# A change to a kernel

A Trainium2 kernel in raw Bass. Each change is traced through the code before it is run; then its result is given, and at the end why.

## The inputs

From the reference program:

~~~python
kernel_name = 'mk_adaln_ffn_d4_seqx_r8_b45e89'
~~~

The reference program's inputs, by name, type and shape:

~~~text
x: float32 [4, 256, 256]
fside_BxSxS_0: float32 [4, 256, 256]
cond_512: float32 [4, 64]
L0_cond_w: float32 [256]
L0_cond_u: float32 [256]
L0_ffn_gate_w: float32 [32, 256]
L0_ffn_gate_bias: float32 [32]
L0_ffn_fc1_w: float32 [128, 256]
L0_ffn_fc2_w: float32 [256, 128]
L0_ffn_w1: float32 [32, 128, 128]
L0_ffn_w2: float32 [32, 128, 128]
L0_ffn_shared_up_w: float32 [512, 256]
L0_ffn_shared_down_w: float32 [256, 512]
L1_cond_w: float32 [256]
L1_cond_u: float32 [256]
L1_ffn_W1: float32 [1024, 256]
L1_ffn_B1: float32 [1024]
L1_ffn_W2: float32 [256, 1024]
L1_ffn_B2: float32 [256]
L2_cond_w: float32 [256]
L2_cond_u: float32 [256]
L2_ffn_gate_weight: float32 [8, 256]
L2_ffn_gate_up_proj: float32 [8, 1024, 256]
L2_ffn_down_proj: float32 [8, 256, 512]
L3_cond_w: float32 [256]
L3_cond_u: float32 [256]
L3_ffn_w1: float32 [1024, 256]
L3_ffn_w2: float32 [1024, 256]
L3_ffn_w3: float32 [256, 1024]
~~~

## The kernel

This version passes the check below. Parts that the changes do not touch are left out, as marked.

~~~python
from contextlib import ExitStack
import concourse.bass as bass
from concourse import mybir
F32 = mybir.dt.float32
F32R = mybir.dt.float32r
BF16 = mybir.dt.bfloat16
ALU = mybir.AluOpType
ACT = mybir.ActivationFunctionType
AX = mybir.AxisListType
P = 128
B, S, C = 4, 256, 256
TOK = B * S
NT = TOK // P
KC = C // P
NBLK = B * KC
HALF = TOK // 2
TH = NT // 2
LAT = INTER = 128
E0, G0 = 32, 4
EG = E0 // G0
SH = 512
HID = 1024
E2, I2 = 8, 512
ROUND = 12582912.0
Q = 127.0
ROUTED_SCALE = 2.5
def wait(eng, sem, value):
    if not isinstance(value, int) or value > 0:
        eng.wait_ge(sem, value)
def build(nc, x_d, kt_d, te_d, w_d, u_d, sm_d, gbias_d, down_d, fc2_d, w1_d, w2_d,
          q1_d, q1b_d, q2_d, q2b_d, rt_d, gu_d, dn_d, t1_d, t2_d, t3_d, out_d):
    with ExitStack() as ctx:
        sems = {}
        def sem(name):
            if name not in sems:
                sems[name] = ctx.enter_context(nc.semaphore(name))
            return sems[name]
# ... lines 38 to 50 left out
        GT = sb("GT", [P, 2, NBLK, S])
# ... lines 52 to 71 left out
        st = sb("st", [P, 12, NT])
# ... lines 73 to 115 left out
        xp = sb("xp", [P, 2, HID])
        gl = sb("gl", [P, 2, HID])
# ... lines 118 to 130 left out
        bank = [ctx.enter_context(nc.psum_tensor(f"bank{i}", [P, 512], F32)) for i in range(8)]
        def one(ap, spec, **kw):
            return ap.rearrange(spec, **kw)
        DONE = [NBLK, 3 * NBLK, 3 * NBLK, 4 * NBLK]
        block = ctx.enter_context(nc.Block())
        @block.sync
        def _(sp):
            for b in range(B):
                sp.dma_start(kT[:, 2 * b:2 * b + 2, :], kt_d[:, 2 * b:2 * b + 2, :]).then_inc(sem(f"kT_in{b}"), 16)
                if b == 0:
                    for dst, src in ((te, te_d), (wl, w_d), (ul, u_d)):
                        sp.dma_start(dst[:], src).then_inc(sem("small_in"), 16)
            for s in range(2):
                sp.dma_start(x[:, TH * s:TH * s + TH, :], x_d[:, TH * s:TH * s + TH, :]).then_inc(sem(f"x_in{s}"), 16)
            sp.dma_start(sm_raw[:], sm_d).then_inc(sem("sm_in"), 16)
            sp.dma_start(gbias[:], gbias_d).then_inc(sem("gbias_in"), 16)
            sp.dma_start(downw[:], down_d).then_inc(sem("down_in"), 16)
            sp.dma_start(fc2w[:], fc2_d).then_inc(sem("fc2_in"), 16)
            for dst, src in ((q1raw, q1_d), (q2raw, q2_d)):
                sp.dma_start(dst[:], src).then_inc(sem("q_in"), 16)
            for dst, src in ((b1bc, q1b_d), (b2bc, q2b_d)):
                sp.dma_start(dst[:], src).then_inc(sem("qb_in"), 16)
            def expert_weights(i, o):
                eg = 2 * i + o
                wait(sp, sem("w1_split"), eg - 1)
                sp.dma_start(w1raw[:, o, :], w1_d[:, eg, :]).then_inc(sem(f"w1_in{o}"), 16)
                wait(sp, sem("y_done"), 8 * eg - 8)
                sp.dma_start(w2raw[:, o, :, :], w2_d[:, eg, :, :]).then_inc(sem(f"w2_in{o}"), 16)
            expert_weights(0, 0)
            expert_weights(0, 1)
            with sp.Fori(1, EG // 2) as i:
                expert_weights(i, 0)
                expert_weights(i, 1)
            sp.wait_ge(sem("x1_ready"), 4)
            sp.dma_start(rtraw[:], rt_d).then_inc(sem("rt_in"), 16)
            def glu_weights(e):
                wait(sp, sem("gu_split"), e)
                sp.dma_start(guraw[:], gu_d[bass.ds(e, 1), :, :, :].rearrange("o p k n -> p (o k) n")
                             ).then_inc(sem("gu_in"), 16)
                wait(sp, sem("dn_split"), e)
                sp.dma_start(dnraw[:], dn_d[bass.ds(e, 1), :, :, :].rearrange("o p k n -> p (o k) n")
                             ).then_inc(sem("dn_in"), 16)
            glu_weights(0)
            sp.wait_ge(sem("x2_ready"), NT)
            for m, src in enumerate((t1_d, t2_d, t3_d)):
                wait(sp, sem("t_quant"), m)
                sp.dma_start(traw[:], src).then_inc(sem("t_in"), 16)
            with sp.Fori(1, E2) as e:
                glu_weights(e)
            for t in range(NT):
                sp.wait_ge(sem("x4_ready"), t + 1)
                sp.dma_start(out_d[:, t, :], x[:, t, :]).then_inc(sem("out_done"), 16)
            sp.wait_ge(sem("out_done"), 16 * NT)
        @block.gpsimd
        def _(pool):
            def wait_alone(name, value):
                wait(pool, sem(name), value)
                if not isinstance(value, int):
                    pool.sem_inc(sem("pool_waited"), 1)
            pool.memset(ident[:], 0.0).then_inc(sem("consts"), 1)
# ... lines 191 to 197 left out
            for low, n in ((low4, G0), (low8, E2)):
                pool.affine_select(out=low[:], in_=low[:], compare_op=ALU.is_gt, fill=0.0, base=0,
                                   pattern=[[1, n], [-1, n]], channel_multiplier=0).then_inc(sem("low_ready"), 1)
            def wkv_sums(n, blk, p):
                wait_alone("eu_ready", n + 1)
                pool.tensor_tensor(eu[:, p, 0, :], eu[:, p, 1, :], kT[:, blk, :], ALU.mult).then_inc(sem("euv_ready"), 1)
                wait_alone("scan_ready", n + 1)
                pool.tensor_tensor(fw[:, p, :, :], fw[:, p, :, :], bw[:, p, :, :], ALU.add).then_inc(sem("both_ready"), 1)
                wait_alone("euv_ready", n + 1)
                wait_alone("both_ready", n + 1)
                pool.tensor_tensor(fw[:, p, :, :], fw[:, p, :, :], eu[:, p, :, :], ALU.add).then_inc(sem("sums_ready"), 1)
# ... lines 209 to 220 left out
            def expert_steps(i, last):
                for o in range(4):
                    q = 4 * i + o
                    wkv_sums(NBLK + q, 2 * i + o // 2, o % 2)
                    if o % 2 and not last:
                        split_w1(i + 1, o // 2)
# ... lines 227 to 239 left out
            for t in range(NT):
                pool.wait_ge(sem("sig_ready"), 2 + t // TH + 1)
                pool.tensor_tensor(x[:, t, :], x[:, t, :], b2bc[:], ALU.add).then_inc(sem("xb_ready"), 1)
            def split_glu(e):
                wait_alone("gu_in", 16 * (e + 1))
                wait_alone("gu_done", 8 * e)
                for k in range(KC):
                    pool.tensor_scalar(guhi[:, k, :], guraw[:, k, :], 1.0, 0.0, ALU.mult, ALU.add).then_inc(sem("gu_high"), 1)
                for k in range(KC):
                    wait_alone("gu_high", 2 * e + k + 1)
                    ins = pool.tensor_tensor(gulo[:, k, :], guraw[:, k, :], guhi[:, k, :].bitcast(F32), ALU.subtract)
                ins.then_inc(sem("gu_split"), 1)
                wait_alone("dn_in", 16 * (e + 1))
                wait_alone("d_done", 8 * e)
                pool.tensor_scalar(dnhi[:], dnraw[:], 1.0, 0.0, ALU.mult, ALU.add).then_inc(sem("dn_high"), 1)
                wait_alone("dn_high", e + 1)
                pool.tensor_tensor(dnlo[:], dnraw[:], dnhi[:].bitcast(F32), ALU.subtract).then_inc(sem("dn_split"), 1)
            split_glu(0)
            for m in range(3):
                pool.wait_ge(sem("tsum_part"), m + 1)
                pool.partition_all_reduce(ws[:, 12 + m:13 + m], ws[:, 9 + m:10 + m], P,
                                          bass.bass_isa.ReduceOp.add).then_inc(sem("tsum_ready"), 1)
                pool.wait_ge(sem("tscale_ready"), m + 1)
                pool.tensor_scalar(traw[:], traw[:], ws[:, 18 + m:19 + m], ROUND, ALU.mult, ALU.add).then_inc(sem("t_step"), 1)
                pool.wait_ge(sem("t_step"), 2 * m + 1)
                pool.tensor_scalar(traw[:], traw[:], ROUND + 1.0, ROUND - 1.0, ALU.min, ALU.max).then_inc(sem("t_step"), 1)
                pool.wait_ge(sem("t_step"), 2 * m + 2)
                pool.tensor_scalar(tw[:, m, :], traw[:], -ROUND, 1.0, ALU.add, ALU.mult).then_inc(sem("t_quant"), 1)
            wkv_sums(3 * NBLK, 0, 0)
            def glu_step(e, p):
                split_glu(e)
                wkv_sums(3 * NBLK + e, e, p)
            glu_step(1, 1)
            with pool.Fori(1, E2 // 2) as i:
                glu_step(2 * i, 0)
                glu_step(2 * i + 1, 1)
            def rms_stats(mean_sq, root, absmax, out, sum_name, max_name, n, out_name):
                pool.wait_ge(sem(sum_name), n)
                pool.tensor_scalar(mean_sq, mean_sq, 1.0, 1e-6, ALU.mult, ALU.add).then_inc(sem("p3"), 1)
                p3[0] += 1
                pool.wait_ge(sem("p3"), p3[0])
                pool.tensor_tensor(root, mean_sq, half, ALU.pow).then_inc(sem("p3"), 1)
                p3[0] += 1
                pool.wait_ge(sem("p3"), p3[0])
                pool.wait_ge(sem(max_name), n)
                pool.tensor_tensor(out, absmax, root, ALU.mult).then_inc(sem(out_name), 1)
            p3 = [0]
            pool.memset(st[:, 11, :], -0.5).then_inc(sem("p3"), 1)
            p3[0] += 1
            pool.wait_ge(sem("p3"), p3[0])
# ... lines 290 to 297 left out
        def _(act):
            act.wait_ge(sem("small_in"), 48)
            act.activation(wl[:], wl[:], ACT.Exp).then_inc(sem("a0"), 1)
            act.wait_ge(sem("a0"), 1)
            act.activation(wl[:], wl[:], ACT.Exp, scale=-1.0).then_inc(sem("wl_ready"), 1)
            act.wait_ge(sem("te_sum"), 1)
            act.activation(tfb[:, 1, :], tfb[:, 0, :], ACT.Exp, scale=-1.0).then_inc(sem("te_exp"), 1)
            def wkv_exp(n, p):
                wait(act, sem("kup_ready"), n + 1)
                act.activation(eu[:, p, 1, :], eu[:, p, 1, :], ACT.Exp).then_inc(sem("eu_ready"), 1)
# ... lines 308 to 312 left out
            def sigmoid_x(l):
                for s in range(2):
                    if l == 0:
                        act.wait_ge(sem(f"x_in{s}"), 16)
                    elif l == 1:
                        act.wait_ge(sem("x1_ready"), 2 * s + 2)
                    elif l == 2:
                        act.wait_ge(sem("x2_ready"), TH * s + TH)
                    else:
                        act.wait_ge(sem("acc_ready"), 8 * (E2 - 1) + TH * s + TH)
                    act.activation(cond[:, TH * s:TH * s + TH, :], x[:, TH * s:TH * s + TH, :],
                                   ACT.Sigmoid).then_inc(sem("sig_ready"), 1)
            def cond_high(n0):
                for s in range(2):
                    for k in range(KC):
                        n = n0 + 2 * s + k
                        act.wait_ge(sem("cT_ready"), n + 1)
                        act.activation(cThi[:, k, HALF * s:HALF * s + HALF], bank[2 + n % 2][:], ACT.Copy
                                       ).then_inc(sem("cT_high"), 1)
# ... lines 332 to 344 left out
            def relu_scaled(q, o, j):
                eg = q // 2 if isinstance(q, int) else None
                t = TH * (o % 2) + j
                wait(act, sem("h0_ready"), 4 * q + j - 1)
                wait(act, sem("z_ready"), 4 * q + j + 1)
                act.wait_ge(sem("cw0_ready"), 1)
                for e in range(4):
                    ins = act.activation(rl[:, j % 2, e * P:e * P + P], bank[j][:, e * P:e * P + P], ACT.Relu,
                                         scale=cw0[:, t, bass.ds(4 * relu_scaled.eg + e, 1)])
                ins.then_inc(sem("r_ready"), 1)
            def hT_copy(q, e):
                wait(act, sem("y_done"), 4 * q + e - 1)
                wait(act, sem("t_ready"), 4 * q + e + 1)
                act.activation(hT[:, e % 2, :], bank[6 + e % 2][:], ACT.Copy).then_inc(sem("hT_ready"), 1)
            relu_scaled.eg = 0
            for j in range(4):
                relu_scaled(0, 0, j)
            def expert_steps(i, last):
                for o in range(4):
                    q = 4 * i + o
                    more = not (last and o == 3)
                    relu_scaled.eg = 2 * i + (o + 1) // 2
                    wkv_exp(NBLK + q, o % 2)
                    if more:
                        relu_scaled(q + 1, (o + 1) % 4, 0)
                        relu_scaled(q + 1, (o + 1) % 4, 1)
                    hT_copy(q, 0)
                    if more:
                        relu_scaled(q + 1, (o + 1) % 4, 2)
                    hT_copy(q, 1)
                    if more:
                        relu_scaled(q + 1, (o + 1) % 4, 3)
                    hT_copy(q, 2)
                    hT_copy(q, 3)
            expert_steps(0, False)
            with act.Fori(1, EG // 2 - 1) as i:
                expert_steps(i, False)
            expert_steps(EG // 2 - 1, True)
# ... lines 383 to 385 left out
            sigmoid_x(1)
            def l1_first(t):
                p = t % 2
                act.wait_ge(sem("q1t_ready"), t + 1)
                wait(act, sem("m1_ready"), t - 1)
                act.activation(qT[:, p, :, :], bank[4][:, 0:C], ACT.Copy, bias=-ROUND).then_inc(sem("q1T_ready"), 1)
            def l1_gelu(t):
                p = t % 2
                wait(act, sem("q2t_ready"), 2 * t - 2)
                act.wait_ge(sem("pre_ready"), t + 1)
                act.activation(gl[:, p, :], xp[:, p, :], ACT.Gelu_apprx_tanh).then_inc(sem("gelu_ready"), 1)
            def l1_second(t, tag=""):
                p = t % 2
                wait(act, sem("m2_ready" + tag), t - 1)
                for h in range(2):
                    act.wait_ge(sem("q2t_ready" + tag), 2 * t + h + 1)
                    act.activation(q2T[:, p, 4 * h:4 * h + 4, :], bank[5 + h][:], ACT.Copy, bias=-ROUND
                                   ).then_inc(sem("q2T_ready" + tag), 1)
            for t in range(-1, NT):
                if t + 1 < NT:
                    l1_first(t + 1)
                if t >= 0:
                    l1_second(t)
                if t + 1 < NT:
                    l1_gelu(t + 1)
            sigmoid_x(2)
            cond_high(4)
            act.wait_ge(sem("lsub_ready"), 1)
            act.activation(r2[:, 1, :, :], r2[:, 1, :, :], ACT.Exp).then_inc(sem("lexp_ready"), 1)
            def silu_gate(u, p):
                wait(act, sem("hh_ready"), u - 1)
                wait(act, sem("gu_done"), u + 1)
                act.activation(sl[:, p, :], bank[2 * p][:], ACT.Silu).then_inc(sem("sl_ready"), 1)
            def glu_step(e, p):
                wkv_exp(3 * NBLK + e, p)
                for j in range(8):
                    silu_gate(8 * e + j, j % 2)
            glu_step(0, 0)
            glu_step(1, 1)
            with act.Fori(1, E2 // 2) as i:
                glu_step(2 * i, 0)
                glu_step(2 * i + 1, 1)
            sigmoid_x(3)
            for t in range(NT):
                act.wait_ge(sem("cond_ready"), 12 + t // 2 + 1)
                ins = act.activation(xp[:, t // TH, C * (t % TH):C * (t % TH) + C], cond[:, t, :], ACT.Square, scale=C ** -0.5, accum_out=st[:, 4, t:t + 1])
            ins.then_inc(sem("c3_sq"), 1)
            def l3_first(t):
                p = t % 2
                act.wait_ge(sem("q1t3_ready"), t + 1)
                wait(act, sem("m13_ready"), t - 1)
                act.activation(qT[:, p, :, :], bank[4][:, 0:C], ACT.Copy, bias=-ROUND).then_inc(sem("q1T3_ready"), 1)
            def l3_silu(t):
                p = t % 2
                act.wait_ge(sem("m13_ready"), t + 1)
                wait(act, sem("h3_ready"), t - 1)
                for h in range(2):
                    ins = act.activation(xp[:, p, 512 * h:512 * h + 512], bank[h][:], ACT.Silu, scale=st[:, 9, t:t + 1])
                ins.then_inc(sem("silu3_ready"), 1)
            def l3_square(t):
                p = t % 2
                act.wait_ge(sem("h3_ready"), t + 1)
                wait(act, sem("h3_sq"), t)
                wait(act, sem("q23_ready"), t - 1)
                act.activation(junk[:], gl[:, p, :], ACT.Square, scale=HID ** -0.5, accum_out=pt[:, 4, p:p + 1]
                               ).then_inc(sem("h3_sq"), 1)
            for t in range(-1, NT):
                if t + 1 < NT:
                    l3_first(t + 1)
                if t >= 0:
                    l1_second(t, "3")
                if t + 1 < NT:
                    l3_silu(t + 1)
                    l3_square(t + 1)
        @block.vector
        def _(dve):
            count = [0]
            def chain(ins):
                count[0] += 1
                ins.then_inc(sem("dve_step"), 1)
                dve.wait_ge(sem("dve_step"), count[0])
            dve.wait_ge(sem("small_in"), 48)
            dve.tensor_reduce(tfb[:, 0, :], te[:], AX.X, ALU.add).then_inc(sem("te_sum"), 1)
            def side_exp(b):
                dve.wait_ge(sem(f"kT_in{b}"), 16)
                dve.tensor_scalar(ekk[:, 2 * b:2 * b + 2, 1, :], kT[:, 2 * b:2 * b + 2, :], 30.0, None, ALU.min
                                  ).then_inc(sem("kmin_ready"), 1)
            side_exp(0)
# ... lines 474 to 487 left out
            def col(ap, i):
                return ap[:, i:i + 1] if isinstance(i, int) else ap[:, bass.ds(i, 1)]
            def wkv_kup(n, l, blk, p):
                wait(dve, sem("sums_ready"), n - 1)
                dve.tensor_scalar(eu[:, p, 1, :], kT[:, blk, :], col(ubf, NBLK * l + blk), 30.0, ALU.add, ALU.min
                                  ).then_inc(sem("kup_ready"), 1)
                dve.tensor_copy(ekb[:, p, :, :], ekk[:, blk, :, :]).then_inc(sem("ekb_ready"), 1)
            def wkv_scan(n, l, blk, p, part):
                d = part % 2
                if part == 0:
                    wait(dve, sem("G_ready"), n - 1)
                if part < 2:
                    dve.tensor_tensor_scan(fw[:, p, d, :], col(decf, NBLK * l + blk).to_broadcast([P, S]),
                                           ekk[:, blk, d, :], 0.0, ALU.mult, ALU.add)
                else:
                    wait(dve, sem("ekb_ready"), n + 1)
                    ins = dve.tensor_tensor_scan(bw[:, p, d, S - 2::-1], ekb[:, p, d, S - 1:0:-1],
                                                 col(decf, NBLK * l + blk).to_broadcast([P, S - 1]), 0.0, ALU.add, ALU.mult)
                    if part == 3:
                        ins.then_inc(sem("scan_ready"), 1)
            def wkv_gain(n, l, blk, p):
                wait(dve, sem("sums_ready"), n + 1)
                dve.tensor_scalar(fw[:, p, 1, :], fw[:, p, 1, :], 1e-8, None, ALU.max).then_inc(sem("den_ready"), 1)
                wait(dve, sem("den_ready"), n + 1)
                dve.reciprocal(fw[:, p, 1, :], fw[:, p, 1, :]).then_inc(sem("rden_ready"), 1)
                wait(dve, sem("rden_ready"), n + 1)
                dve.scalar_tensor_tensor(out=GT[:, l % 2, blk, :], in0=fw[:, p, 0, :], scalar=col(gf, blk),
                                         in1=fw[:, p, 1, :], op0=ALU.mult, op1=ALU.mult).then_inc(sem("G_ready"), 1)
# ... lines 516 to 529 left out
            def make_cond(l):
                for b in range(B):
                    m = 4 * l + b
                    dve.wait_ge(sem("G_turned"), m + 1)
                    dve.wait_ge(sem("sig_ready"), 2 * l + b // 2 + 1)
                    dve.tensor_tensor(cond[:, 2 * b:2 * b + 2, :], bank[b % 2][:].rearrange("p (t c) -> p t c", t=2),
                                      cond[:, 2 * b:2 * b + 2, :], ALU.mult).then_inc(sem("cond_ready"), 1)
# ... lines 537 to 568 left out
            def r(i, n=NT * E0):
                return rt[:, i, 0:n]
            def g8(i, w=8):
                return rt[:, i, 0:NT * G0 * w].rearrange("p (t w) -> p t w", w=w)
# ... lines 573 to 595 left out
            def over8(i):
                return rt[:, i, 0:NT * G0].rearrange("p (t o) -> p t o", o=1).to_broadcast([P, NT * G0, 8])
# ... lines 598 to 624 left out
            def expert_h(q, o, j):
                wait(dve, sem("r_ready"), 4 * q + j + 1)
                dve.scalar_tensor_tensor(out=hx[:, o % 2, j, :], in0=bank[j][:], scalar=0.0, in1=rl[:, j % 2, :],
                                         op0=ALU.max, op1=ALU.mult).then_inc(sem("h0_ready"), 1)
# ... lines 629 to 631 left out
            def expert_steps(i, last):
                for o in range(4):
                    q = 4 * i + o
                    n, l, blk, p = NBLK + q, 1 + o % 2, 2 * i + o // 2, o % 2
                    wkv_kup(n, l, blk, p)
                    for j in range(4):
                        if j < 2:
                            wkv_scan(n, l, blk, p, 2 * j)
                            wkv_scan(n, l, blk, p, 2 * j + 1)
                        if not (last and o == 3):
                            expert_h(q + 1, o + 1, j)
                    wkv_gain(n, l, blk, p)
            expert_steps(0, False)
            with dve.Fori(1, EG // 2 - 1) as i:
                expert_steps(i, False)
            expert_steps(EG // 2 - 1, True)
            dve.wait_ge(sem("wmax_ready"), 1)
            chain(dve.reciprocal(ws[:, 4:6], ws[:, 2:4]))
            dve.tensor_scalar(ws[:, 6:8], ws[:, 4:6], Q, None, ALU.mult).then_inc(sem("wscale_ready"), 1)
            dve.wait_ge(sem("wscale_ready"), 1)
            chain(dve.tensor_scalar(ws[:, 4:6], ws[:, 2:4], 1.0 / (Q * Q), None, ALU.mult))
            for v in range(4):
                dve.wait_ge(sem("fo_ready"), v + 1)
# ... lines 655 to 661 left out
            chain(dve.tensor_scalar(st[:, 3, :], st[:, 0, :], ws[:, 4:5], None, ALU.mult))
            def quant_rows(t, scale, ready, free):
                p = t % 2
                wait(dve, sem(free), t - 1)
                dve.tensor_scalar(qf[:, p, :], cond[:, t, :], scale[:, t:t + 1], ROUND, ALU.mult, ALU.add
                                  ).then_inc(sem(ready), 1)
            def l1_pre(t):
                p = t % 2
                dve.wait_ge(sem("m1_ready"), t + 1)
                wait(dve, sem("gelu_ready"), t - 1)
                for h in range(2):
                    ins = dve.scalar_tensor_tensor(out=xp[:, p, 512 * h:512 * h + 512], in0=bank[2 * p + h][:],
                                                   scalar=st[:, 3, t:t + 1], in1=b1bc[:, 512 * h:512 * h + 512],
                                                   op0=ALU.mult, op1=ALU.add)
                ins.then_inc(sem("pre_ready"), 1)
            def l1_quant(t):
                p = t % 2
                dve.wait_ge(sem("gelu_ready"), t + 1)
                chain(dve.tensor_reduce(pt[:, 0, p:p + 1], gl[:, p, :], AX.X, ALU.max, apply_absolute_value=True))
                chain(dve.reciprocal(pt[:, 1, p:p + 1], pt[:, 0, p:p + 1]))
                dve.tensor_scalar(pt[:, 3, p:p + 1], pt[:, 0, p:p + 1], ws[:, 5:6], None, ALU.mult)
                chain(dve.tensor_scalar(pt[:, 2, p:p + 1], pt[:, 1, p:p + 1], Q, None, ALU.mult))
                dve.tensor_scalar(gl[:, p, :], gl[:, p, :], pt[:, 2, p:p + 1], ROUND, ALU.mult, ALU.add
                                  ).then_inc(sem("q2_ready"), 1)
            def l1_out(t):
                dve.wait_ge(sem("m2_ready"), t + 1)
                dve.wait_ge(sem("xb_ready"), t + 1)
                dve.scalar_tensor_tensor(out=x[:, t, :], in0=bank[7][:, 0:C], scalar=pt[:, 3, t % 2:t % 2 + 1],
                                         in1=x[:, t, :], op0=ALU.mult, op1=ALU.add).then_inc(sem("x2_ready"), 1)
            dve.wait_ge(sem("qb_in"), 32)
            quant_rows(0, st[:, 2, :], "q1_ready", "q1t_ready")
            for t in range(-1, NT + 1):
                if t + 2 < NT:
                    quant_rows(t + 2, st[:, 2, :], "q1_ready", "q1t_ready")
                if t + 1 < NT:
                    l1_pre(t + 1)
                if t >= 1:
                    l1_out(t - 1)
                if 0 <= t < NT:
                    l1_quant(t)
            make_cond(2)
            dve.wait_ge(sem("rt_in"), 16)
            chain(dve.tensor_copy(rthi[:], rtraw[:]))
            dve.tensor_tensor(rtlo[:], rtraw[:], rthi[:].bitcast(F32), ALU.subtract).then_inc(sem("rt_split"), 1)
            cond_low(4)
            lg = bank[4][:, 0:NT * E2].rearrange("p (t e) -> p t e", e=E2)
            def per_token(i):
                return r2[:, i, :, 0:1].to_broadcast([P, NT, E2])
            dve.wait_ge(sem("logit_ready"), 1)
            chain(dve.tensor_reduce(r2[:, 0, :, 0:1], lg, AX.X, ALU.max))
# ... lines 712 to 715 left out
            chain(dve.tensor_tensor(r2[:, 4, :, :], r2[:, 1, :, :], per_token(3), ALU.mult))
            sq = [r2c[:, i, :, :].rearrange("p t (g h) -> p t g h", g=E2) for i in range(2)]
            ranks(r2[:, 4, :, :], low8, E2, sq[0], sq[1], r2[:, 5, :, :])
            chain(dve.tensor_scalar(r2[:, 5, :, :], r2[:, 5, :, :], 2.0, None, ALU.is_lt))
            chain(dve.tensor_tensor(r2[:, 6, :, :], r2[:, 5, :, :], r2[:, 4, :, :], ALU.mult))
            chain(dve.tensor_reduce(r2[:, 7, :, 0:1], r2[:, 6, :, :], AX.X, ALU.add))
            chain(dve.reciprocal(r2[:, 8, :, 0:1], r2[:, 7, :, 0:1]))
            chain(dve.tensor_tensor(cw2[:], r2[:, 6, :, :], per_token(8), ALU.mult))
            for m in range(3):
                dve.wait_ge(sem("t_in"), 16 * m + 16)
                dve.tensor_reduce(ws[:, 9 + m:10 + m], traw[:], AX.X, ALU.add, apply_absolute_value=True).then_inc(sem("tsum_part"), 1)
                dve.wait_ge(sem("tsum_ready"), m + 1)
                chain(dve.tensor_scalar(ws[:, 15 + m:16 + m], ws[:, 12 + m:13 + m], 1.0 / (C * HID), 1e-5, ALU.mult, ALU.max))
                dve.reciprocal(ws[:, 18 + m:19 + m], ws[:, 15 + m:16 + m]).then_inc(sem("tscale_ready"), 1)
            def glu_h(e, s, j):
# ... lines 731 to 739 left out
            cw2f = cw2[:].rearrange("p t e -> p (t e)")
            def glu_step(e, p):
                n = 3 * NBLK + e
                wkv_kup(n, 3, e, p)
                for s in range(2):
                    for j in range(4):
                        glu_h(e, s, j)
                        if j % 2:
                            wkv_scan(n, 3, e, p, 2 * s + j // 2)
                wkv_gain(n, 3, e, p)
                for t in range(NT):
                    v = 8 * e + t
                    wait(dve, sem("d_done"), v + 1)
                    dve.scalar_tensor_tensor(out=x[:, t, :], in0=bank[4 + t % 4][:, 0:C], scalar=col(cw2f, E2 * t + e),
                                             in1=x[:, t, :], op0=ALU.mult, op1=ALU.add).then_inc(sem("acc_ready"), 1)
            glu_step(0, 0)
            glu_step(1, 1)
            with dve.Fori(1, E2 // 2) as i:
                glu_step(2 * i, 0)
                glu_step(2 * i + 1, 1)
            make_cond(3)
            dve.wait_ge(sem("cond_ready"), 16)
            dve.tensor_reduce(st[:, 6, :], cond[:], AX.X, ALU.max, apply_absolute_value=True).then_inc(sem("c3_max"), 1)
            dve.tensor_scalar(ws[:, 21:24], ws[:, 15:18], 1.0 / Q, None, ALU.mult)
            dve.wait_ge(sem("c3_stat"), 1)
            chain(dve.tensor_scalar(st[:, 7, :], st[:, 7, :], 1e-5, None, ALU.max))
            chain(dve.reciprocal(st[:, 8, :], st[:, 7, :]))
            chain(dve.tensor_tensor(st[:, 8, :], st[:, 8, :], st[:, 5, :], ALU.mult))
            dve.tensor_scalar(st[:, 8, :], st[:, 8, :], Q, None, ALU.mult)
            dve.tensor_scalar(st[:, 9, :], st[:, 7, :], ws[:, 21:22], None, ALU.mult)
            chain(dve.tensor_scalar(st[:, 10, :], st[:, 7, :], ws[:, 22:23], None, ALU.mult))
            def l3_h(t):
                p = t % 2
                dve.wait_ge(sem("silu3_ready"), t + 1)
                wait(dve, sem("q2t_ready3"), 2 * t - 2)
                for h in range(2):
                    ins = dve.scalar_tensor_tensor(out=gl[:, p, 512 * h:512 * h + 512], in0=bank[2 + h][:],
                                                   scalar=st[:, 10, t:t + 1], in1=xp[:, p, 512 * h:512 * h + 512],
                                                   op0=ALU.mult, op1=ALU.mult)
                ins.then_inc(sem("h3_ready"), 1)
            def l3_max(t):
                p = t % 2
                dve.wait_ge(sem("h3_ready"), t + 1)
                dve.tensor_reduce(pt[:, 6, p:p + 1], gl[:, p, :], AX.X, ALU.max, apply_absolute_value=True
                                  ).then_inc(sem("h3_max"), 1)
            def l3_quant(t):
                p = t % 2
                dve.wait_ge(sem("h3_stat"), t + 1)
                chain(dve.tensor_scalar(pt[:, 0, p:p + 1], pt[:, 7, p:p + 1], 1e-5, None, ALU.max))
                chain(dve.reciprocal(pt[:, 1, p:p + 1], pt[:, 0, p:p + 1]))
                dve.tensor_scalar(pt[:, 3, p:p + 1], pt[:, 0, p:p + 1], ws[:, 23:24], None, ALU.mult)
                chain(dve.tensor_scalar(pt[:, 2, p:p + 1], pt[:, 1, p:p + 1], pt[:, 5, p:p + 1], Q, ALU.mult, ALU.mult))
                dve.tensor_scalar(gl[:, p, :], gl[:, p, :], pt[:, 2, p:p + 1], ROUND, ALU.mult, ALU.add
                                  ).then_inc(sem("q23_ready"), 1)
            def l3_out(t):
                dve.wait_ge(sem("m2_ready3"), t + 1)
                dve.scalar_tensor_tensor(out=x[:, t, :], in0=bank[7][:, 0:C], scalar=pt[:, 3, t % 2:t % 2 + 1],
                                         in1=x[:, t, :], op0=ALU.mult, op1=ALU.add).then_inc(sem("x4_ready"), 1)
            quant_rows(0, st[:, 8, :], "q13_ready", "q1t3_ready")
            for t in range(-1, NT + 1):
                if t + 2 < NT:
                    quant_rows(t + 2, st[:, 8, :], "q13_ready", "q1t3_ready")
                if t >= 1:
                    l3_out(t - 1)
                if 0 <= t < NT:
                    l3_quant(t)
                if t + 1 < NT:
                    l3_h(t + 1)
                    l3_max(t + 1)
        @block.tensor
        def _(pe):
            def mm3(out, lhs, rhs, start, stop):
                pe.matmul(out, lhs[0], rhs[0], start=start, stop=False)
                pe.matmul(out, lhs[0], rhs[1], start=False, stop=False)
                return pe.matmul(out, lhs[1], rhs[0], start=False, stop=stop)
            def turn_gain(l):
                for b in range(B):
                    m = 4 * l + b
                    pe.wait_ge(sem("G_ready"), 2 * b + 2 if l == 0 else DONE[l])
                    wait(pe, sem("cond_ready"), m - 1)
                    for u in range(2):
                        for k in range(KC):
                            ins = pe.transpose(bank[b % 2][:, u * C + k * P:u * C + k * P + P],
                                               GT[:, l % 2, 2 * b + k, u * P:u * P + P], ident[:])
                    ins.then_inc(sem("G_turned"), 1)
# ... lines 825 to 833 left out
            def cT(k, a, b):
                return cThi[:, k, a:b], cTlo[:, k, a:b]
# ... lines 836 to 904 left out
            def expert_steps(i, last):
                for o in range(4):
                    q = 4 * i + o
                    z = (lambda j: None) if last and o == 3 else (lambda j: expert_z(q + 1, i, o + 1, j))
                    z(0)
                    z(1)
                    expert_turn(q, o, 0)
                    z(2)
                    expert_turn(q, o, 1)
                    expert_y(q, i, o, 0)
                    z(3)
                    expert_turn(q, o, 2)
                    expert_y(q, i, o, 1)
                    expert_turn(q, o, 3)
                    expert_y(q, i, o, 2)
                    expert_y(q, i, o, 3)
# ... lines 921 to 934 left out
                                        start=True, stop=True)
                    ins.then_inc(sem("fo_ready"), 1)
            turn_gain_1 = turn_gain
            pe.wait_ge(sem("x1_ready"), 2)
            turn_gain_1(1)
            pe.wait_ge(sem("q_quant"), 2)
            def first(t, tag, quant, free, quants, weights, banks):
                p = t % 2
                pe.wait_ge(sem(quant), t + 1)
                wait(pe, sem("q1T" + tag + "_ready"), t)
                for k in range(KC):
                    ins = pe.transpose(bank[4][:, k * P:k * P + P], qf[:, p, k * P:k * P + P], ident[:])
                ins.then_inc(sem("q1t" + tag + "_ready"), 1)
                pe.wait_ge(sem("q1T" + tag + "_ready"), t + 1)
                wait(pe, sem(free[0]), t + free[1])
                for b, w in zip(banks(p), weights):
                    for k in range(KC):
                        ins = pe.matmul(bank[b][:], qT[:, p, k, :], w(k), start=(k == 0), stop=(k == KC - 1))
                ins.then_inc(sem("m1" + tag + "_ready"), 1)
            def second(t, tag, quant, out_ready, weight):
                p = t % 2
                pe.wait_ge(sem(quant), t + 1)
                for h in range(2):
                    wait(pe, sem("q2T_ready" + tag), 2 * t - 1 + h)
                    for j in range(4):
                        c = 4 * h + j
                        ins = pe.transpose(bank[5 + h][:, j * P:j * P + P], gl[:, p, c * P:c * P + P], ident[:])
                    ins.then_inc(sem("q2t_ready" + tag), 1)
                wait(pe, sem(out_ready), t)
                for c in range(8):
                    if c % 4 == 0:
                        pe.wait_ge(sem("q2T_ready" + tag), 2 * t + c // 4 + 1)
                    ins = pe.matmul(bank[7][:, 0:C], q2T[:, p, c, :], weight(c), start=(c == 0), stop=(c == 7))
                ins.then_inc(sem("m2_ready" + tag), 1)
            w_first = [lambda k, h=h: q1w[:, k, 512 * h:512 * h + 512] for h in range(2)]
            pe.wait_ge(sem("cond_ready"), 8)
            for t in range(-1, NT):
                if t + 1 < NT:
                    first(t + 1, "", "q1_ready", ("pre_ready", -1), None, w_first, lambda p: (2 * p, 2 * p + 1))
                if t >= 0:
                    second(t, "", "q2_ready", "x2_ready", lambda c: q2w[:, c, :])
            turn_gain(2)
            turn_cond(2, 4)
            pe.wait_ge(sem("rt_split"), 1)
            pe.wait_ge(sem("cT_low"), 8)
            for t in range(NT):
                for k in range(KC):
                    ins = mm3(bank[4][:, t * E2:t * E2 + E2], cT(k, t * P, t * P + P), (rthi[:, k, :], rtlo[:, k, :]),
                              k == 0, k == KC - 1)
            ins.then_inc(sem("logit_ready"), 1)
            def glu_step(e):
                pe.wait_ge(sem("gu_split"), e + 1)
                for s in range(2):
                    for j in range(4):
                        u, p = 8 * e + 4 * s + j, j % 2
                        wait(pe, sem("hh_ready"), u - 1)
                        for up in range(2):
                            for k in range(KC):
                                w = slice(up * I2 + j * P, up * I2 + j * P + P)
                                ins = mm3(bank[2 * p + up][:], (guhi[:, k, w], gulo[:, k, w]),
                                          cT(k, HALF * s, HALF * s + HALF), k == 0, k == KC - 1)
                        ins.then_inc(sem("gu_done"), 1)
                pe.wait_ge(sem("dn_split"), e + 1)
                for s in range(2):
                    wait(pe, sem("hlo_ready"), 8 * e + 4 * s + 4)
                    for t in range(TH):
                        v = 8 * e + 4 * s + t
                        wait(pe, sem("acc_ready"), v - 3)
                        for j in range(4):
                            ins = mm3(bank[4 + t][:, 0:C], (hhi[:, s, j, t * P:t * P + P], hlo[:, s, j, t * P:t * P + P]),
                                      (dnhi[:, j, :], dnlo[:, j, :]), j == 0, j == 3)
                        ins.then_inc(sem("d_done"), 1)
            pe.wait_ge(sem("lexp_ready"), 1)
            glu_step(0)
            with pe.Fori(1, E2) as e:
                glu_step(e)
            turn_gain(3)
            pe.wait_ge(sem("t_quant"), 3)
            pe.wait_ge(sem("cond_ready"), 16)
            w_first = [lambda k, m=m, h=h: tw[:, m, HID * k + 512 * h:HID * k + 512 * h + 512]
                       for m in range(2) for h in range(2)]
            for t in range(-1, NT):
                if t + 1 < NT:
                    first(t + 1, "3", "q13_ready", ("h3_ready", 0), None, w_first, lambda p: (0, 1, 2, 3))
                if t >= 0:
                    second(t, "3", "q23_ready", "x4_ready", lambda c: tw[:, 2, C * c:C * c + C])
def kernel(x, fside_BxSxS_0, cond_512, L0_cond_w, L0_cond_u, L0_ffn_gate_w, L0_ffn_gate_bias, L0_ffn_fc1_w,
           L0_ffn_fc2_w, L0_ffn_w1, L0_ffn_w2, L0_ffn_shared_up_w, L0_ffn_shared_down_w, L1_cond_w, L1_cond_u,
           L1_ffn_W1, L1_ffn_B1, L1_ffn_W2, L1_ffn_B2, L2_cond_w, L2_cond_u, L2_ffn_gate_weight,
           L2_ffn_gate_up_proj, L2_ffn_down_proj, L3_cond_w, L3_cond_u, L3_ffn_w1, L3_ffn_w2, L3_ffn_w3):
    import numpy as np
    import concourse.bacc as bacc
    from concourse.bass_utils import run_bass_kernel_spmd
    def rows(w, inner):
        w = np.asarray(w).T
        return w.reshape(inner // P, P, w.shape[1]).transpose(1, 0, 2)
    def spread(v):
        v = np.asarray(v).reshape(1, -1)
        return np.broadcast_to(v, (P, v.shape[1]))
    def channels(*vs):
        return np.stack([np.asarray(v).reshape(KC, P).T for v in vs], axis=1)
# ... lines 1036 to 1039 left out
    ins = {
        "x": xs.reshape(NT, P, C).transpose(1, 0, 2),
        "kt": np.asarray(fside_BxSxS_0).reshape(B, S, KC, P).transpose(3, 0, 2, 1).reshape(P, NBLK, S),
        "te": spread(cond_512).reshape(P, B, 64),
        "w": channels(L0_cond_w, L1_cond_w, L2_cond_w, L3_cond_w),
        "u": channels(L0_cond_u, L1_cond_u, L2_cond_u, L3_cond_u),
# ... lines 1046 to 1060 left out
    for name, a in ins.items():
        a = np.ascontiguousarray(a)
        arrays["in_" + name] = a
        args.append(nc.dram_tensor("in_" + name, a.shape, mybir.dt.from_np(a.dtype), kind="ExternalInput").ap())
    out = nc.dram_tensor("out_x", (P, NT, C), F32, kind="ExternalOutput").ap()
# ... lines 1066 to 1069 left out
~~~

## The check

Each version is built for the chip and then run in the instruction-level simulator with its race detector on. The run must end, and the outputs must be finite and agree with the reference within bounds. A version can fail by a data race, a semaphore race, a deadlock, NaN or inf, wrong values, a read of memory that it has not written, or a refusal by the build. The simulator fills memory that was never written with NaN and refuses most reads of bytes that still belong to an earlier tile. The race detector takes semaphore waits and drains, with what follows from them, as order. Queue order serves between TensorE's matmuls and transposes, except in the row-tile case below; on another engine it does not order a compute instruction's write after an earlier compute instruction's read, whatever the distance. It also counts as data races, when nothing orders them, two engines on one PSUM bank and 32-partition quadrant, reads included; two matmuls from different row tiles of one tiling mode into one bank and quadrant; and two Pool instructions in which different Q7 cores both read or both write the same 16 partitions, the cores being counted from each operand's start partition. A wait on an engine's compute instruction covers its earlier compute instructions. Most reads of SBUF or PSUM bytes last written under another tensor's name are refused, padding included.

## Change 1, to the kernel above

~~~diff
--- before.py
+++ after.py
@@ -255,7 +255,7 @@
                 wait_alone("dn_high", e + 1)
                 pool.tensor_tensor(dnlo[:], dnraw[:], dnhi[:].bitcast(F32), ALU.subtract).then_inc(sem("dn_split"), 1)
             split_glu(0)
-            for m in range(3):
+            def ternary(m):
                 pool.wait_ge(sem("tsum_part"), m + 1)
                 pool.partition_all_reduce(ws[:, 12 + m:13 + m], ws[:, 9 + m:10 + m], P,
                                           bass.bass_isa.ReduceOp.add).then_inc(sem("tsum_ready"), 1)
@@ -269,8 +269,15 @@
             def glu_step(e, p):
                 split_glu(e)
                 wkv_sums(3 * NBLK + e, e, p)
-            glu_step(1, 1)
-            with pool.Fori(1, E2 // 2) as i:
+            split_glu(1)
+            ternary(0)
+            ternary(1)
+            wkv_sums(3 * NBLK + 1, 1, 1)
+            split_glu(2)
+            ternary(2)
+            wkv_sums(3 * NBLK + 2, 2, 0)
+            glu_step(3, 1)
+            with pool.Fori(2, E2 // 2) as i:
                 glu_step(2 * i, 0)
                 glu_step(2 * i + 1, 1)
             def rms_stats(mean_sq, root, absmax, out, sum_name, max_name, n, out_name):
@@ -364,11 +371,11 @@
                     q = 4 * i + o
                     more = not (last and o == 3)
                     relu_scaled.eg = 2 * i + (o + 1) // 2
-                    wkv_exp(NBLK + q, o % 2)
                     if more:
                         relu_scaled(q + 1, (o + 1) % 4, 0)
                         relu_scaled(q + 1, (o + 1) % 4, 1)
                     hT_copy(q, 0)
+                    wkv_exp(NBLK + q, o % 2)
                     if more:
                         relu_scaled(q + 1, (o + 1) % 4, 2)
                     hT_copy(q, 1)
@@ -401,13 +408,13 @@
                     act.wait_ge(sem("q2t_ready" + tag), 2 * t + h + 1)
                     act.activation(q2T[:, p, 4 * h:4 * h + 4, :], bank[5 + h][:], ACT.Copy, bias=-ROUND
                                    ).then_inc(sem("q2T_ready" + tag), 1)
-            for t in range(-1, NT):
-                if t + 1 < NT:
-                    l1_first(t + 1)
+            for t in range(-2, NT):
+                if t + 2 < NT:
+                    l1_first(t + 2)
+                if 0 <= t + 1 < NT:
+                    l1_gelu(t + 1)
                 if t >= 0:
                     l1_second(t)
-                if t + 1 < NT:
-                    l1_gelu(t + 1)
             sigmoid_x(2)
             cond_high(4)
             act.wait_ge(sem("lsub_ready"), 1)
@@ -433,30 +440,31 @@
             def l3_first(t):
                 p = t % 2
                 act.wait_ge(sem("q1t3_ready"), t + 1)
-                wait(act, sem("m13_ready"), t - 1)
+                wait(act, sem("m13_ready"), 2 * t - 2)
                 act.activation(qT[:, p, :, :], bank[4][:, 0:C], ACT.Copy, bias=-ROUND).then_inc(sem("q1T3_ready"), 1)
             def l3_silu(t):
                 p = t % 2
-                act.wait_ge(sem("m13_ready"), t + 1)
-                wait(act, sem("h3_ready"), t - 1)
                 for h in range(2):
-                    ins = act.activation(xp[:, p, 512 * h:512 * h + 512], bank[h][:], ACT.Silu, scale=st[:, 9, t:t + 1])
-                ins.then_inc(sem("silu3_ready"), 1)
+                    act.wait_ge(sem("m13_ready"), 2 * t + h + 1)
+                    wait(act, sem("h3_ready"), 2 * t + h - 3)
+                    act.activation(xp[:, p, 512 * h:512 * h + 512], bank[h][:], ACT.Silu, scale=st[:, 9, t:t + 1]
+                                   ).then_inc(sem("silu3_ready"), 1)
             def l3_square(t):
                 p = t % 2
-                act.wait_ge(sem("h3_ready"), t + 1)
+                act.wait_ge(sem("h3_ready"), 2 * t + 2)
                 wait(act, sem("h3_sq"), t)
                 wait(act, sem("q23_ready"), t - 1)
                 act.activation(junk[:], gl[:, p, :], ACT.Square, scale=HID ** -0.5, accum_out=pt[:, 4, p:p + 1]
                                ).then_inc(sem("h3_sq"), 1)
-            for t in range(-1, NT):
-                if t + 1 < NT:
-                    l3_first(t + 1)
+            for t in range(-2, NT):
+                if 0 <= t + 1 < NT:
+                    l3_silu(t + 1)
+                if t + 2 < NT:
+                    l3_first(t + 2)
+                if 0 <= t + 1 < NT:
+                    l3_square(t + 1)
                 if t >= 0:
                     l1_second(t, "3")
-                if t + 1 < NT:
-                    l3_silu(t + 1)
-                    l3_square(t + 1)
         @block.vector
         def _(dve):
             count = [0]
@@ -635,12 +643,12 @@
                     n, l, blk, p = NBLK + q, 1 + o % 2, 2 * i + o // 2, o % 2
                     wkv_kup(n, l, blk, p)
                     for j in range(4):
-                        if j < 2:
-                            wkv_scan(n, l, blk, p, 2 * j)
-                            wkv_scan(n, l, blk, p, 2 * j + 1)
                         if not (last and o == 3):
                             expert_h(q + 1, o + 1, j)
-                    wkv_gain(n, l, blk, p)
+                        wkv_scan(n, l, blk, p, j)
+                        if j == 2 and o:
+                            wkv_gain(n - 1, 1 + (o - 1) % 2, 2 * i + (o - 1) // 2, 1 - p)
+                wkv_gain(n, l, blk, p)
             expert_steps(0, False)
             with dve.Fori(1, EG // 2 - 1) as i:
                 expert_steps(i, False)
@@ -689,16 +697,15 @@
                 dve.scalar_tensor_tensor(out=x[:, t, :], in0=bank[7][:, 0:C], scalar=pt[:, 3, t % 2:t % 2 + 1],
                                          in1=x[:, t, :], op0=ALU.mult, op1=ALU.add).then_inc(sem("x2_ready"), 1)
             dve.wait_ge(sem("qb_in"), 32)
-            quant_rows(0, st[:, 2, :], "q1_ready", "q1t_ready")
-            for t in range(-1, NT + 1):
-                if t + 2 < NT:
-                    quant_rows(t + 2, st[:, 2, :], "q1_ready", "q1t_ready")
-                if t + 1 < NT:
+            for t in range(-3, NT + 1):
+                if t + 3 < NT:
+                    quant_rows(t + 3, st[:, 2, :], "q1_ready", "q1t_ready")
+                if 0 <= t + 1 < NT:
                     l1_pre(t + 1)
+                if 0 <= t < NT:
+                    l1_quant(t)
                 if t >= 1:
                     l1_out(t - 1)
-                if 0 <= t < NT:
-                    l1_quant(t)
             make_cond(2)
             dve.wait_ge(sem("rt_in"), 16)
             chain(dve.tensor_copy(rthi[:], rtraw[:]))
@@ -721,7 +728,7 @@
             chain(dve.tensor_reduce(r2[:, 7, :, 0:1], r2[:, 6, :, :], AX.X, ALU.add))
             chain(dve.reciprocal(r2[:, 8, :, 0:1], r2[:, 7, :, 0:1]))
             chain(dve.tensor_tensor(cw2[:], r2[:, 6, :, :], per_token(8), ALU.mult))
-            for m in range(3):
+            def ternary_scale(m):
                 dve.wait_ge(sem("t_in"), 16 * m + 16)
                 dve.tensor_reduce(ws[:, 9 + m:10 + m], traw[:], AX.X, ALU.add, apply_absolute_value=True).then_inc(sem("tsum_part"), 1)
                 dve.wait_ge(sem("tsum_ready"), m + 1)
@@ -753,7 +760,10 @@
                     dve.scalar_tensor_tensor(out=x[:, t, :], in0=bank[4 + t % 4][:, 0:C], scalar=col(cw2f, E2 * t + e),
                                              in1=x[:, t, :], op0=ALU.mult, op1=ALU.add).then_inc(sem("acc_ready"), 1)
             glu_step(0, 0)
+            ternary_scale(0)
+            ternary_scale(1)
             glu_step(1, 1)
+            ternary_scale(2)
             with dve.Fori(1, E2 // 2) as i:
                 glu_step(2 * i, 0)
                 glu_step(2 * i + 1, 1)
@@ -770,16 +780,15 @@
             chain(dve.tensor_scalar(st[:, 10, :], st[:, 7, :], ws[:, 22:23], None, ALU.mult))
             def l3_h(t):
                 p = t % 2
-                dve.wait_ge(sem("silu3_ready"), t + 1)
                 wait(dve, sem("q2t_ready3"), 2 * t - 2)
                 for h in range(2):
-                    ins = dve.scalar_tensor_tensor(out=gl[:, p, 512 * h:512 * h + 512], in0=bank[2 + h][:],
+                    dve.wait_ge(sem("silu3_ready"), 2 * t + h + 1)
+                    dve.scalar_tensor_tensor(out=gl[:, p, 512 * h:512 * h + 512], in0=bank[2 + h][:],
                                                    scalar=st[:, 10, t:t + 1], in1=xp[:, p, 512 * h:512 * h + 512],
-                                                   op0=ALU.mult, op1=ALU.mult)
-                ins.then_inc(sem("h3_ready"), 1)
+                                                   op0=ALU.mult, op1=ALU.mult).then_inc(sem("h3_ready"), 1)
             def l3_max(t):
                 p = t % 2
-                dve.wait_ge(sem("h3_ready"), t + 1)
+                dve.wait_ge(sem("h3_ready"), 2 * t + 2)
                 dve.tensor_reduce(pt[:, 6, p:p + 1], gl[:, p, :], AX.X, ALU.max, apply_absolute_value=True
                                   ).then_inc(sem("h3_max"), 1)
             def l3_quant(t):
@@ -795,17 +804,16 @@
                 dve.wait_ge(sem("m2_ready3"), t + 1)
                 dve.scalar_tensor_tensor(out=x[:, t, :], in0=bank[7][:, 0:C], scalar=pt[:, 3, t % 2:t % 2 + 1],
                                          in1=x[:, t, :], op0=ALU.mult, op1=ALU.add).then_inc(sem("x4_ready"), 1)
-            quant_rows(0, st[:, 8, :], "q13_ready", "q1t3_ready")
-            for t in range(-1, NT + 1):
-                if t + 2 < NT:
-                    quant_rows(t + 2, st[:, 8, :], "q13_ready", "q1t3_ready")
+            for t in range(-3, NT + 1):
+                if t + 3 < NT:
+                    quant_rows(t + 3, st[:, 8, :], "q13_ready", "q1t3_ready")
+                if 0 <= t + 1 < NT:
+                    l3_h(t + 1)
+                    l3_max(t + 1)
+                if 0 <= t < NT:
+                    l3_quant(t)
                 if t >= 1:
                     l3_out(t - 1)
-                if 0 <= t < NT:
-                    l3_quant(t)
-                if t + 1 < NT:
-                    l3_h(t + 1)
-                    l3_max(t + 1)
         @block.tensor
         def _(pe):
             def mm3(out, lhs, rhs, start, stop):
@@ -938,7 +946,7 @@
             pe.wait_ge(sem("x1_ready"), 2)
             turn_gain_1(1)
             pe.wait_ge(sem("q_quant"), 2)
-            def first(t, tag, quant, free, quants, weights, banks):
+            def first(t, tag, quant, weights, banks):
                 p = t % 2
                 pe.wait_ge(sem(quant), t + 1)
                 wait(pe, sem("q1T" + tag + "_ready"), t)
@@ -946,11 +954,15 @@
                     ins = pe.transpose(bank[4][:, k * P:k * P + P], qf[:, p, k * P:k * P + P], ident[:])
                 ins.then_inc(sem("q1t" + tag + "_ready"), 1)
                 pe.wait_ge(sem("q1T" + tag + "_ready"), t + 1)
-                wait(pe, sem(free[0]), t + free[1])
-                for b, w in zip(banks(p), weights):
+                if not tag:
+                    wait(pe, sem("pre_ready"), t - 1)
+                for n, (b, w) in enumerate(zip(banks(p), weights)):
+                    if tag and n % 2 == 0:
+                        wait(pe, sem("h3_ready"), 2 * t + n // 2 - 1)
                     for k in range(KC):
                         ins = pe.matmul(bank[b][:], qT[:, p, k, :], w(k), start=(k == 0), stop=(k == KC - 1))
-                ins.then_inc(sem("m1" + tag + "_ready"), 1)
+                    if n % 2:
+                        ins.then_inc(sem("m1" + tag + "_ready"), 1)
             def second(t, tag, quant, out_ready, weight):
                 p = t % 2
                 pe.wait_ge(sem(quant), t + 1)
@@ -968,9 +980,9 @@
                 ins.then_inc(sem("m2_ready" + tag), 1)
             w_first = [lambda k, h=h: q1w[:, k, 512 * h:512 * h + 512] for h in range(2)]
             pe.wait_ge(sem("cond_ready"), 8)
-            for t in range(-1, NT):
-                if t + 1 < NT:
-                    first(t + 1, "", "q1_ready", ("pre_ready", -1), None, w_first, lambda p: (2 * p, 2 * p + 1))
+            for t in range(-2, NT):
+                if t + 2 < NT:
+                    first(t + 2, "", "q1_ready", w_first, lambda p: (2 * p, 2 * p + 1))
                 if t >= 0:
                     second(t, "", "q2_ready", "x2_ready", lambda c: q2w[:, c, :])
             turn_gain(2)
@@ -1012,10 +1024,10 @@
             pe.wait_ge(sem("t_quant"), 3)
             pe.wait_ge(sem("cond_ready"), 16)
             w_first = [lambda k, m=m, h=h: tw[:, m, HID * k + 512 * h:HID * k + 512 * h + 512]
-                       for m in range(2) for h in range(2)]
-            for t in range(-1, NT):
-                if t + 1 < NT:
-                    first(t + 1, "3", "q13_ready", ("h3_ready", 0), None, w_first, lambda p: (0, 1, 2, 3))
+                       for h in range(2) for m in range(2)]
+            for t in range(-2, NT):
+                if t + 2 < NT:
+                    first(t + 2, "3", "q13_ready", w_first, lambda p: (0, 2, 1, 3))
                 if t >= 0:
                     second(t, "3", "q23_ready", "x4_ready", lambda c: tw[:, 2, C * c:C * c + C])
 def kernel(x, fside_BxSxS_0, cond_512, L0_cond_w, L0_cond_u, L0_ffn_gate_w, L0_ffn_gate_bias, L0_ffn_fc1_w,
~~~

### Trace

1. The hunks, in order:
- Pool: the `for m in range(3)` body becomes `def ternary(m)` (`traw`, `ws`, `tw`, `tsum_ready`, `t_step`, `t_quant`).
- Pool: `split_glu(1)`, `ternary(0)`, `ternary(1)`, sums 1, `split_glu(2)`, `ternary(2)`, sums 2, `glu_step(3, 1)`, then the loop from 2.
- ACT: `wkv_exp` moves behind `hT_copy(q, 0)`.
- ACT layer 1: `l1_first` runs two ahead and `l1_gelu` precedes `l1_second`.
- ACT layer 3: `m13_ready`, `h3_ready` and `silu3_ready` count halves.
- DVE: one scan part per j, and `wkv_gain` one block late.
- DVE layer 1: `quant_rows` runs three ahead and `l1_out` comes last.
- DVE: `ternary_scale(m)` is placed around `glu_step(1, 1)`.
- DVE layer 3: per-half `h3_ready` and a new order.
- PE: `first` is reworked, loops start at -2, and layer 3 banks go in order 0, 2, 1, 3.
No hunk touches the sync block.

2. Expert phase, DVE. Does the late gain lose its slot? At block n, part 0 waits `G_ready` >= n-1, so gains 0..n-2 are done and slot p (last used by n-2) is free. With o=1, n=9: parts 0, 1, 2 run, then gain 8 writes slot `1 - p` = 0 and waits `sums_ready` >= 9. For o=3, gain n-1 comes at j=2 and gain n after the loop, so four gains per trip are issued. The next trip's o=0 skips the late gain because the trailing one did it. Parts 0 and 1 write fw only, parts 2 and 3 bw; `scan_ready` rises at part 3, whose completion covers the earlier parts. The `wkv_kup` wait of `sums_ready` >= n-1 implies Pool saw `scan_ready` for n-2, so `ekb[p]` is also free. Closed on the printed lines.

3. Expert phase, ACT. Can `wkv_exp` behind `hT_copy(q, 0)` make a cycle? The exp of q now needs `t_ready` >= 4q+1, which PE raises in `expert_turn(q, o, 0)`; `hx` for q was written by `expert_h` in the previous step. DVE's gain n-1 needs only the exp of q-1, earlier on ACT. `relu_scaled(q+1, ..., 0)` and `(…, 1)` need `h0_ready` up to 4(q+1), the previous step's output. The waits of `expert_turn`, `expert_z` and `split_w1` are left out, but no printed line closes a cycle.

4. Layer 1. PE runs first(0), first(1), first(2), second(0), and so on. first(2) waits `pre_ready` >= 1, so banks 0 and 1 have been read by pre(0). `m1_ready` rises once per t, since n%2 is true only for n=1 of two weights. DVE runs quant_rows 0, 1, 2, pre 0, quant_rows 3, pre 1, l1_quant 0, then quant_rows 4, pre 2, l1_quant 1, out 0. quant_rows(3) waits `q1t_ready` >= 2, supplied by first(1). ACT runs first 0, first 1, gelu 0, first 2, gelu 1, second 0; gelu(2) waits `q2t_ready` >= 2, from second(0). Bank 4 is rewritten only after `q1T_ready` >= t. Does l1_quant(t) overwrite `pt[:, 3, p]` before out(t-2) has read it? out(t-2) is issued in trip t-1, and the chained steps in l1_quant(t) wait for later DVE instructions, which cover it. Last trip t=8: only out(7), waiting `m2_ready` >= 8, raised by second(7). Layer 1 closes.

5. Ternary weights against the GLU weights. Who supplies what `split_glu(1)` waits for? Its first line is `wait_alone("gu_in", 16 * (e + 1))`, so `gu_in` >= 32. The SP block is printed in full. It issues `glu_weights(0)`, giving `gu_in` = 16, then waits `x2_ready` >= NT, then runs:
`for m, src in enumerate((t1_d, t2_d, t3_d)): wait(sp, sem("t_quant"), m)`, each followed by a load of `traw`.
Only after this comes `with sp.Fori(1, E2) as e: glu_weights(e)`, whose first trip would bring `gu_in` to 32.
For m=0 there is no wait and `t_in` goes to 16. For m=1 SP waits `t_quant` >= 1.

6. Who raises `t_quant`? Only the last line of `ternary(m)`, on Pool. The new Pool order is `split_glu(0)`, `wkv_sums(24, 0, 0)`, `split_glu(1)`, `ternary(0)`. The context line `wkv_sums(3 * NBLK, 0, 0)` stands between the definition and the calls and supplies no `t_quant`.
State at the stop: `gu_in` = 16, `t_quant` = 0, `t_in` = 16. Pool stands at `gu_in` >= 32 before ternary(0); SP stands at `t_quant` >= 1 before glu_weights(1). Pool waits on SP and SP waits on Pool.
Could another queue issue a load that raises `gu_in`? The sole printed increment is in `glu_weights`, within the SP block, which has no second caller before the ternary loop. Both queues obey their program order in waiting, so no schedule gets past this.

7. The other engines then stall. DVE finishes `glu_step(0, 0)`, enters `ternary_scale(0)`, raises `tsum_part` to 1 and waits `tsum_ready` >= 1, which Pool never sends. PE's `glu_step(1)` waits `gu_split` >= 2. ACT's `wkv_exp` for n=25 waits `kup_ready`, which DVE has not issued. Nothing outside the pair releases either queue. Before the change, Pool ran all three ternary steps before `split_glu(1)`, so SP reached its loop.

8. Layer 3, briefly, though unreachable. `m13_ready` becomes 2t+h+1, with weights in h-major order into banks 0, 2, 1, 3: half 0 uses banks 0 and 2, half 1 banks 1 and 3, matching `bank[h]` and `bank[2 + h]`. PE waits `h3_ready` >= 2t+n//2-1 before refilling each half: for t=1, 1 and 2, the two halves of t=0. `l3_first` waits 2t-2, all of t-2. `xp[:, p]` waits 2t+h-3, half h of t-2. The counts agree.

9. Weighing: the wait cycle of steps 5 and 6 is certain on every schedule and comes after expert and layer 1 code in which no printed line shows a race. The build can accept it, since every name and operand exists already. The forecast is a hang at `split_glu(1)`.

Verdict before the run: it deadlocks (chance of passing: 2 in 100).

### Result

The version deadlocked.

~~~text
DeadlockException: Deadlock detected!
simulate(): machine quiescent with 14 timeline(s) still parked — deadlock:
  Core 0: PL waits for SP, SP waits for PL.
  The program has branches, so an instruction said to be still to come may never run.
  Core 0: PL is stuck at I-531 (EventSemaphore, just before kernel.py:247): gu_in (Sem122) is 16 and must be >= 32. SP I-204 (DMACopy, kernel.py:168) would add 16, but comes 6 instructions after I-191, where SP is stuck.
  Core 0: SP is stuck at I-191 (DMACopy, kernel.py:177): t_quant (Sem126) is 0 and must be >= 1. PL I-55
~~~

## Trying a fix

Steps 5 and 6 found this cycle: PL is stuck with gu_in at 16, needing 32, at kernel.py:247, and SP with t_quant at 0, needing 1, at kernel.py:177. SP must load GLU expert 1 before the ternary loads, as Pool now splits it first.

~~~diff
--- before.py
+++ after.py
@@ -173,8 +173,9 @@
             glu_weights(0)
             sp.wait_ge(sem("x2_ready"), NT)
+            glu_weights(1)
             for m, src in enumerate((t1_d, t2_d, t3_d)):
                 wait(sp, sem("t_quant"), m)
                 sp.dma_start(traw[:], src).then_inc(sem("t_in"), 16)
-            with sp.Fori(1, E2) as e:
+            with sp.Fori(2, E2) as e:
                 glu_weights(e)
             for t in range(NT):
~~~

The load of expert 1 needs only gu_split and dn_split at 1, which split_glu(0) gives. Then ternary(0) and ternary(1) release the second and third loads of traw, and expert 2 follows before Pool needs gu_in at 48. Each expert is still loaded once. The remaining risk is a fault hidden in the reordered layer 3, whose printed counts agree, or in left-out lines such as glu_h. Chance of passing: 85 in 100.

The patched version passed the check.

The run confirms the new SP order through all three ternary steps, and reached layer 3; it was not run on a chip. The patch cures the fault and keeps the change. The first `traw` load loses its freedom from `dn_split` >= 1. "SP must load GLU expert 1 before the ternary loads" is too strong: the load for m = 0 has no wait, so before the load for m = 1 suffices. "before Pool needs gu_in at 48" is not ensured: Pool may arrive first and wait.

## Why change 1 failed

A queue's later instructions stay behind its blocked wait; the message shows this for SP, and is cut off where it comes to Pool's increment, which the printed Pool code places behind `split_glu(1)`. So a load that a step of an engine needs must not stand on SP behind a wait for a later step of that engine. Before the change all three ternary steps preceded `split_glu(1)`, which protected the same lines. A chip would hang too, since the debugging page of the Trainium skill lists an unsatisfiable set of semaphore waits as a cause of hangs; not run there.

The trace in hindsight. The forecast was right, and steps 5 and 6 decided it. Step 3 left a doubt over `expert_turn`, `expert_z` and `split_w1`, which are not printed; the stop lay past that phase, so no deadlock arose there. The failing run did not reach the layer 3 code of step 8; the patched version ran through it and passed.

To carry over. When a step on one engine is moved ahead of another, list the loads it waits for and check that the DMA queue issues them before any load that itself waits on the step now placed later.
